# A change to a kernel

A Trainium2 kernel in raw Bass for eight cores. Each change is traced through the code before it is run; then its result is given, and at the end why.

## The inputs

From the reference program:

~~~python
kernel_name = 'mk_adj_resnorm_d2_adj_r2_579776'
_drawn_inputs = setup_inputs
def setup_inputs(seed: int=0):
    np.random.seed(seed)
    _w = jnp.asarray
    def _rec_inputs():
        import jax
        import jax.numpy as jnp
        _gk = jax.random.key(seed)
        x = 7.22e-05 + 1 * jax.random.normal(jax.random.fold_in(_gk, 1), (8, 1024, 256), jnp.float32)
        _w = (1.0 + jnp.arange(1024, dtype=jnp.float32)) ** (-0.5)
        _w = _w / _w.mean()
        _pij = jnp.clip(0.0078125 * _w[:, None] * _w[None, :], 0.0, 1.0)
        _a = jax.random.uniform(jax.random.fold_in(_gk, 2), (8, 1024, 1024)) < _pij
        _a = jnp.logical_or(_a, jnp.swapaxes(_a, -1, -2))
        _a = jnp.logical_or(_a, jnp.eye(1024, dtype=bool))
        _af = _a.astype(jnp.float32)
        _af = _af * jax.random.uniform(jax.random.fold_in(_gk, 3), (8, 1024, 1024), jnp.float32, 0.05, 1)
        adj = _af
        return (x, adj)
    x, adj = _rec_inputs()
    def _L0_gnn_setup():
        import jax, jax.numpy as jnp
        import numpy as np
        key = jax.random.key(seed)
        k1, k2, k3 = jax.random.split(key, 3)
        B, N, F, D = (8, 1024, 256, 256)
        x = jax.random.normal(k1, (B, N, F), dtype=jnp.float32)
        a = jax.random.uniform(k2, (B, N, N), dtype=jnp.float32)
        kernel = jax.random.normal(k3, (F, D), dtype=jnp.float32) * (1.0 / np.sqrt(F))
        return {'x': x, 'a': a, 'kernel': kernel}
    _L0_gnn_all = _L0_gnn_setup()
    _L0_gnn_in = {k: v for k, v in _L0_gnn_all.items() if k in ('kernel',)}
    del _L0_gnn_all
    def _L1_gnn_setup():
        import jax, jax.numpy as jnp
        import numpy as np
        EPS = 1e-06
        key = jax.random.key(seed)
        k1, k2, k3 = jax.random.split(key, 3)
        B, N, F, O = (8, 2048, 256, 256)
        x = jax.random.normal(k1, (B, N, F), dtype=jnp.float32)
        adj = jax.random.uniform(k2, (B, N, N), dtype=jnp.float32)
        W = jax.random.normal(k3, (O, 2 * F), dtype=jnp.float32) * (1.0 / np.sqrt(2 * F))
        return {'x': x, 'adj': adj, 'W': W}
    _L1_gnn_all = _L1_gnn_setup()
    _L1_gnn_in = {k: v for k, v in _L1_gnn_all.items() if k in ('W',)}
    del _L1_gnn_all
    return {'x': x, 'adj': adj, 'L0_gnn_kernel': _L0_gnn_in['kernel'], 'L1_gnn_W': _L1_gnn_in['W']}
def setup_inputs(seed=0):
    import zlib
    import numpy as np
    out = dict(_drawn_inputs(seed))
    spreads = {}
    factors = {}
    for name, (base, spread) in spreads.items():
        noise = np.random.default_rng([zlib.crc32(name.encode()), seed]).standard_normal(out[name].shape)
        drawn = base * np.exp(spread * noise) if base else spread * noise
        out[name] = jnp.asarray(drawn.astype(out[name].dtype))
    for name, factor in factors.items():
        out[name] = (out[name] * factor).astype(out[name].dtype)
    return out
~~~

## The kernel

This version passes the check below. Lines that stand in the diff are not repeated here, as marked.

~~~python
import concourse.bass as bass
from concourse import mybir
from contextlib import ExitStack
P = 128
def graph_layers(nc: bass.Bass, adjt: bass.AP, x: bass.AP, xt: bass.AP, k0: bass.AP, w1: bass.AP, out: bass.AP):
    fp32, fp16, bf16, u32 = mybir.dt.float32, mybir.dt.float16, mybir.dt.bfloat16, mybir.dt.uint32
    ALU = mybir.AluOpType
    ACT = mybir.ActivationFunctionType
    AX = mybir.AxisListType
    T = adjt.shape[0]
    F = x.shape[2]
    FT = F // P
    PIECES = xt.shape[0]
    PER = T // PIECES
    N = T * P
    LN_EPS = 1e-5
    DEG_EPS = 1e-6
    DOWN = 2.0 ** -13
    LEAST = 2.0 ** -20
    LEAST_Y = 2.0 ** -10
    EXPONENT = 0x7F800000
    X1_UP = 2.0 ** 11
    Z_DOWN = 2.0 ** -19
# ... lines 24 to 32 stand in the diff
            return ctx.enter_context(nc.sbuf_tensor(name, shape, dt))
        def ps(name):
            return ctx.enter_context(nc.psum_tensor(name, [P, 512], fp32))
        def sem(name):
            return ctx.enter_context(nc.semaphore(name))
        def sems(name, n):
            return [sem(f"{name}{i}") for i in range(n)]
# ... lines 40 to 46 stand in the diff
        x_in, x_up = sb("x_in", [P, T, F]), sb("x_up", [P, T, F])
# ... lines 48 to 54 stand in the diff
        x1t_h, x1t_l = sb("x1t_h", [P, T, FT, P], fp16), sb("x1t_l", [P, T, FT, P], fp16)
        u, v, pre1, res = sb("u", [P, T, F]), sb("v", [P, 2, F]), sb("pre1", [P, 2, F]), sb("res", [P, T, F])
        stats, moments = sb("stats", [P, 2, T, 6]), sb("moments", [P, 2, T, 2])
        last_stats = sb("last_stats", [P, 2, 6])
        std, rstd, less_mean = sb("std", [P, 2, T]), sb("rstd", [P, 2, T]), sb("less_mean", [P, T])
# ... lines 60 to 65 stand in the diff
        deg, deg_least, deg_q = sb("deg", [P, T]), sb("deg_least", [P, T]), sb("deg_q", [P, 1])
        deg_kept, deg_scaled, rdeg = sb("deg_kept", [P, T]), sb("deg_scaled", [P, T]), sb("rdeg", [P, T])
        agg_ps = [ps(f"agg_ps{i}") for i in range(3)]
        sum_ps = ps("sum_ps")
        tr_ps, uz_ps = [ps(f"tr_ps{i}") for i in range(2)], [ps(f"uz_ps{i}") for i in range(2)]
        y_banks = uz_ps + tr_ps
        k_ps, y_sum_ps, mask_ps = agg_ps[0], agg_ps[1], agg_ps[2]
        agg1_ps = [sum_ps, agg_ps[2], agg_ps[0], agg_ps[1]]
        LATE = len(agg1_ps)
        def pair(p):
            return slice(PER * p, PER * (p + 1))
        def y_pair(p):
            return y_banks[p][:].rearrange("p (t f) -> p t f", t=PER)
        def half(h):
            return slice(h * F // 2, (h + 1) * F // 2)
        def last_bank(h):
            return agg1_ps[(T - 1 + h) % LATE]
        def col(tile, c):
            return tile[:, c:c + 1]
        k_loaded, w_loaded, stored = sem("k_loaded"), sem("w_loaded"), sem("stored")
        xt_loaded, adj_loaded, x_loaded = sems("xt_loaded", PIECES), sems("adj_loaded", T), sems("x_loaded", 3)
        warm_ready, ident_zero, ident_ready, consts = sem("warm_ready"), sem("ident_zero"), sem("ident_ready"), sem("consts")
        k_mag_ready, k_top_done, k_top_ready, k_row_ready = sem("k_mag_ready"), sem("k_top_done"), sem("k_top_ready"), sem("k_row_ready")
        k_all_done, k_down_ready, y_sum_done, ys_ready = sem("k_all_done"), sem("k_down_ready"), sem("y_sum_done"), sem("ys_ready")
# ... lines 90 to 100 stand in the diff
        agg1_done, v_ready, pre1_ready, out_ready = sem("agg1_done"), sem("v_ready"), sem("pre1_ready"), sem("out_ready")
        stats_ready, moments_ready, std_ready, rstd_ready = (sems(n, 2) for n in ("stats_ready", "moments_ready", "std_ready", "rstd_ready"))
        X_PARTS = [(0, 2), (2, 4), (4, T)]
        X_PART_OF = [0, 0, 1, 1, 2, 2, 2, 2]
        STORES = [(0, T // 2), (T // 2, T - 2), (T - 2, T - 1), (T - 1, T)]
        block = ctx.enter_context(nc.Block())
        @block.sync
        def _(sp):
            def load_xt(p):
                sp.dma_start(xt_in[:, p], xt[p]).then_inc(xt_loaded[p], 16)
            def load_adj(i):
                sp.dma_start(adj_in[:, i], adjt[i]).then_inc(adj_loaded[i], 16)
            def load_x(part):
                first, end = X_PARTS[part]
                sp.dma_start(x_in[:, first:end], x[:, first:end]).then_inc(x_loaded[part], 16)
            sp.dma_start(k_in[:], k0).then_inc(k_loaded, 16)
            for p in range(PIECES):
                load_xt(p)
            load_adj(0)
            load_adj(1)
            load_x(0)
            load_adj(2)
            sp.dma_start(w_in[:], w1).then_inc(w_loaded, 16)
            load_adj(3)
            load_x(1)
            load_adj(4)
            load_adj(5)
            load_x(2)
            load_adj(6)
            load_adj(7)
            for first, end in STORES:
                sp.wait_ge(out_ready, end)
                sp.dma_start(out[:, first:end], res[:, first:end]).then_inc(stored, 16)
            sp.wait_ge(stored, 16 * len(STORES))
        @block.gpsimd
        def _(pool):
            nc.gpsimd.memset(ident[:], 0.0).then_inc(ident_zero, 1)
            pool.wait_ge(ident_zero, 1)
            nc.gpsimd.affine_select(out=ident[:], in_=ident[:], compare_op=ALU.not_equal, fill=1.0, base=0,
                                    pattern=[[-1, P]], channel_multiplier=1).then_inc(ident_ready, 1)
            nc.gpsimd.memset(ones_row[:], 1.0).then_inc(consts, 1)
            nc.gpsimd.memset(eps1[:], LN_EPS * X1_UP ** 2).then_inc(consts, 1)
            nc.gpsimd.memset(down[:], DOWN).then_inc(consts, 1)
            nc.gpsimd.memset(least[:], LEAST / P).then_inc(consts, 1)
# ... lines 145 to 179 stand in the diff
        def _(pe):
            def project_y(p):
                pe.wait_ge(xt_loaded[p], 16)
                for t in range(PER):
                    for k in range(FT):
                        last = nc.tensor.matmul(y_pair(p)[:, t], xt_in[:, p, k, t * P:(t + 1) * P], k_in[:, k],
                                                start=(k == 0), stop=(k == FT - 1))
                last.then_inc(y_done, 1)
            def sum_rows(i):
                pe.wait_ge(abs_ready, i // PER + 1)
                for k in range(FT):
                    last = nc.tensor.matmul(mask_ps[:, i:i + 1], xt_abs[:, i // PER, k, i % PER * P:(i % PER + 1) * P], ones[:, 0:1],
                                            start=(k == 0), stop=(k == FT - 1))
                last.then_inc(mask_done, 1)
# ... lines 194 to 229 stand in the diff
                last.then_inc(agg0_done, 1)
            def aggregate1(i, first=0, end=T):
# ... lines 232 to 240 stand in the diff
                for k in range(first, end):
                    if i < LATE:
                        pe.wait_ge(zl_ready, k + 1)
                    nc.tensor.matmul(bank[:, 0:F], adj_block(adj_h, i, k), z_h[:, k], start=(k == 0), stop=False)
                    nc.tensor.matmul(bank[:, 0:F], adj_block(adj_h, i, k), z_l[:, k], start=False, stop=False)
                    last = nc.tensor.matmul(bank[:, 0:F], adj_block(adj_l, i, k), z_h[:, k], start=False, stop=(k == T - 1))
                if end == T:
                    last.then_inc(agg1_done, 1)
            def aggregate1_last():
                i = T - 1
                for h in range(2):
                    bank = last_bank(h)[:, half(h)]
                    pe.wait_ge(v_ready, i + h - LATE + 1)
                    for k in range(T):
                        nc.tensor.matmul(bank, adj_block(adj_h, i, k), z_h[:, k, half(h)], start=(k == 0), stop=False)
                        nc.tensor.matmul(bank, adj_block(adj_h, i, k), z_l[:, k, half(h)], start=False, stop=False)
                        last = nc.tensor.matmul(bank, adj_block(adj_l, i, k), z_h[:, k, half(h)], start=False, stop=(k == T - 1))
                    last.then_inc(agg1_done, 1)
            def transpose_x1(i):
                pe.wait_ge(x1_ready, i + 1)
# ... lines 261 to 267 stand in the diff
            def project_uz(i):
                pe.wait_ge(x1tl_ready, i + 1)
                if i >= 2:
# ... lines 271 to 277 stand in the diff
                    nc.tensor.matmul(uz_ps[i % 2][:], x1t_l[:, i, k], w_h[:, k], start=False, stop=False)
                if i == 0:
                    pe.wait_ge(wl_ready, 1)
                for k in range(FT):
                    last = nc.tensor.matmul(uz_ps[i % 2][:], x1t_h[:, i, k], w_l[:, k], start=False, stop=(k == FT - 1))
                last.then_inc(uz_done, 1)
            pe.wait_ge(warm_ready, 1)
            for _ in range(WARM_UPS):
                nc.tensor.matmul(agg_ps[2][:, 0:2 * P], warm[:, 0:P], warm[:], start=True, stop=True)
            pe.wait_ge(k_loaded, 16)
            project_y(0)
            pe.wait_ge(ident_ready, 1)
# ... lines 290 to 296 stand in the diff
            pe.wait_ge(k_down_ready, 1)
            for p in range(PIECES):
                sum_x(p)
            nc.tensor.matmul(y_sum_ps[:, 0:1], down[:], least_y[:], start=False, stop=True).then_inc(y_sum_done, 1)
# ... lines 301 to 324 stand in the diff
                transpose_x1(i - 2)
                low_y_high(i)
            aggregate1(0, 0, 5)
            project_uz(T - 3)
            transpose_x1(T - 2)
            aggregate1(1, 0, 5)
            project_uz(T - 2)
            transpose_x1(T - 1)
# ... lines 333 to 342 stand in the diff
        @block.scalar
        def _(act):
            def abs_x(p):
                act.wait_ge(xt_loaded[p], 16)
                with nc.allow_low_precision("a bound from above that only sets a power of two"):
                    nc.scalar.activation(xt_abs[:, p], xt_in[:, p], ACT.Abs, accum_out=x_sums[:, p:p + 1]).then_inc(abs_ready, 1)
# ... lines 349 to 364 stand in the diff
                if layer == 0:
                    act.wait_ge(eps0_ready, i + 1)
                nc.scalar.activation(std[:, layer, i:i + 1], moments[:, layer, i, 1:2], ACT.Sqrt, bias=eps1[:] if layer else col(eps0, i),
                                     scale=1.0 if layer else 1.0 / X1_UP ** 2).then_inc(std_ready[layer], 1)
            def x1t_high(i):
                act.wait_ge(tr_done, i + 1)
                if i >= 2:
                    act.wait_ge(uz_done, i - 1)
                nc.scalar.activation(x1t_h[:, i].rearrange("p k m -> p (k m)"), tr_ps[i % 2][:, 0:F], ACT.Copy).then_inc(x1th_ready, 1)
            def take_z(i):
                act.wait_ge(uz_done, i + 1)
                nc.scalar.activation(z_h[:, i], uz_ps[i % 2][:, F:2 * F], ACT.Copy, scale=Z_DOWN).then_inc(zh_ready, 1)
            def take_u(i):
                if i == 0:
                    act.wait_ge(inv_w_ready, 1)
                act.wait_ge(zl_ready, i + 1)
                nc.scalar.activation(u[:, i], uz_ps[i % 2][:, 0:F], ACT.Copy, scale=inv_w[:]).then_inc(u_ready, 1)
            act.wait_ge(consts, 4)
            nc.scalar.activation(root_first[:], eps1[:], ACT.Sqrt)
            abs_x(0)
            abs_x(1)
# ... lines 386 to 406 stand in the diff
            take_z(T - 3)
            x1t_high(T - 2)
            take_u(T - 3)
            take_z(T - 2)
            x1t_high(T - 1)
            take_u(T - 2)
            take_z(T - 1)
            take_u(T - 1)
            for i in range(T):
# ... lines 416 to 448 stand in the diff
                dve.wait_ge(stats_ready[layer], T + 1 if halves else i + 1)
                nc.vector.bn_aggr(moments[:, layer, i], last_stats[:].rearrange("p h s -> p (h s)") if halves else stats[:, layer, i]).then_inc(moments_ready[layer], 1)
            def negate_mean(i):
                dve.wait_ge(moments_ready[0], i + 1)
                nc.vector.tensor_scalar(col(less_mean, i), moments[:, 0, i, 0:1], -1.0, None, ALU.mult).then_inc(less_ready, 1)
            def inverse_root(layer, i):
                dve.wait_ge(std_ready[layer], i + 1)
                nc.vector.reciprocal(rstd[:, layer, i:i + 1], std[:, layer, i:i + 1]).then_inc(rstd_ready[layer], 1)
            def norm1(i):
                dve.wait_ge(rstd_ready[1], i + 1)
# ... lines 459 to 464 stand in the diff
                nc.vector.tensor_tensor(x1t_l[:, i].rearrange("p k m -> p (k m)"), tr_ps[i % 2][:, 0:F],
                                        x1t_h[:, i].rearrange("p k m -> p (k m)"), ALU.subtract).then_inc(x1tl_ready, 1)
            def z_low(i):
# ... lines 468 to 482 stand in the diff
                dve.wait_ge(deg_step, 4)
                nc.vector.tensor_scalar(deg_scaled[:], deg[:], deg_q[:], None, ALU.mult).then_inc(deg_step, 1)
                dve.wait_ge(deg_step, 5)
                nc.vector.reciprocal(rdeg[:], deg_scaled[:]).then_inc(rdeg_ready, 1)
            def divide(i):
                if i == 0:
                    dve.wait_ge(rdeg_ready, 1)
                dve.wait_ge(u_ready, i + 1)
                dve.wait_ge(agg1_done, i + 1)
                nc.vector.scalar_tensor_tensor(v[:, i % 2], agg1_ps[i % LATE][:, 0:F], rdeg[:, i:i + 1], u[:, i],
                                               ALU.mult, ALU.add).then_inc(v_ready, 1)
            def residual(i):
                dve.wait_ge(v_ready, i + 1)
                nc.vector.scalar_tensor_tensor(pre1[:, i % 2], v[:, i % 2], 0.0, x1[:, i], ALU.max, ALU.add).then_inc(pre1_ready, 1)
            def divide_half(h):
                dve.wait_ge(u_ready, T)
                dve.wait_ge(agg1_done, T + h)
                nc.vector.scalar_tensor_tensor(v[:, (T - 1) % 2, half(h)], last_bank(h)[:, half(h)], rdeg[:, T - 1:T],
                                               u[:, T - 1, half(h)], ALU.mult, ALU.add).then_inc(v_ready, 1)
            def residual_half(h):
                dve.wait_ge(v_ready, T + h)
                nc.vector.scalar_tensor_tensor(pre1[:, (T - 1) % 2, half(h)], v[:, (T - 1) % 2, half(h)], 0.0, x1[:, T - 1, half(h)],
                                               ALU.max, ALU.add).then_inc(pre1_ready, 1)
            def sums_half(h):
                dve.wait_ge(pre1_ready, T + h)
                nc.vector.bn_stats(last_stats[:, h], pre1[:, (T - 1) % 2, half(h)]).then_inc(stats_ready[1], 1)
            nc.vector.memset(warm[:], 0.0).then_inc(warm_ready, 1)
            dve.wait_ge(k_loaded, 16)
            nc.vector.tensor_reduce(k_mag[:], k_in[:], AX.XY, ALU.max, apply_absolute_value=True).then_inc(k_mag_ready, 1)
            dve.wait_ge(k_top_done, 1)
            nc.vector.tensor_reduce(k_top[:], k_ps[0:1, 0:P], AX.X, ALU.max).then_inc(k_top_ready, 1)
            dve.wait_ge(k_top_ready, 1)
            dve.wait_ge(consts, 1)
# ... lines 516 to 554 stand in the diff
            norm0_first(T - 1)
            inverse_root(0, T - 1)
            z_low(T - 3)
            x1t_low(T - 2)
            inverse_degrees()
            z_low(T - 2)
            x1t_low(T - 1)
            z_low(T - 1)
            divide(0)
            residual(0)
            sums(1, 0)
            for i in range(1, T - 2):
                divide(i)
                variance(1, i - 1)
                residual(i)
                inverse_root(1, i - 1)
                sums(1, i)
                norm1(i - 1)
            i, last = T - 2, T - 1
            variance(1, i - 1)
            inverse_root(1, i - 1)
            norm1(i - 1)
            divide(i)
            residual(i)
            sums(1, i)
            divide_half(0)
            variance(1, i)
            residual_half(0)
            inverse_root(1, i)
            sums_half(0)
            divide_half(1)
            residual_half(1)
            sums_half(1)
            variance(1, last)
            norm1(i)
            inverse_root(1, last)
            norm1(last)
def kernel(x, adj, L0_gnn_kernel, L1_gnn_W):
    import numpy as np
    import concourse.bacc as bacc
    from concourse.bass_utils import run_bass_kernel_spmd
    x, adj, k0, w1 = (np.asarray(a) for a in (x, adj, L0_gnn_kernel, L1_gnn_W))
    B, N, F = x.shape
    T, FT = N // P, F // P
    PIECES = T // 2
    split = {
        "adjt": adj.reshape(B, T, P, T, P).transpose(0, 1, 4, 3, 2).reshape(B, T, P, T * P),
        "x": x.reshape(B, T, P, F).transpose(0, 2, 1, 3),
        "xt": x.reshape(B, PIECES, N // PIECES, FT, P).transpose(0, 1, 4, 3, 2),
    }
    shared = {
        "k0": k0.reshape(FT, P, F).transpose(1, 0, 2),
        "w1": w1.reshape(F, 2, FT, P).transpose(3, 2, 1, 0).reshape(P, FT, 2 * F),
    }
    split, shared = ({n: np.ascontiguousarray(a) for n, a in arrays.items()} for arrays in (split, shared))
    per_core = [{**{n: a[b] for n, a in split.items()}, **shared} for b in range(B)]
    nc = bacc.Bacc("TRN2", target_bir_lowering=False, num_devices=1)
    aps = {n: nc.dram_tensor(n, a.shape, mybir.dt.from_np(a.dtype), kind="ExternalInput").ap() for n, a in per_core[0].items()}
    out = nc.dram_tensor("out", (P, T, F), mybir.dt.float32, kind="ExternalOutput").ap()
    graph_layers(nc, aps["adjt"], aps["x"], aps["xt"], aps["k0"], aps["w1"], out)
    results = run_bass_kernel_spmd(nc, per_core, core_ids=list(range(B))).results
    return np.stack([r["out"].transpose(1, 0, 2).reshape(N, F) for r in results])
~~~

## The check

Each version is built for the chip and then run in the instruction-level simulator with its race detector on. The run must end, and the outputs must be finite and agree with the reference within bounds. A version can fail by a data race, a semaphore race, a deadlock, NaN or inf, wrong values, a read of memory that it has not written, or a refusal by the build. The simulator fills memory that was never written with NaN and refuses most reads of bytes that still belong to an earlier tile. The race detector takes semaphore waits and drains, with what follows from them, as order. Queue order serves between TensorE's matmuls and transposes, except in the row-tile case below; on another engine it does not order a compute instruction's write after an earlier compute instruction's read, whatever the distance. It also counts as data races, when nothing orders them, two engines on one PSUM bank and 32-partition quadrant, reads included; two matmuls from different row tiles of one tiling mode into one bank and quadrant; and two Pool instructions in which different Q7 cores both read or both write the same 16 partitions, the cores being counted from each operand's start partition. A wait on an engine's compute instruction covers its earlier compute instructions. Most reads of SBUF or PSUM bytes last written under another tensor's name are refused, padding included.

## Change 1, to the kernel above

~~~diff
--- before.py
+++ after.py
@@ -24,9 +24,7 @@
     MASKED = 2.0 ** 40
     WARM_UPS = 16
     assert T == 8 and PER == 2 and FT == 2
-    OF_ADJ, OF_W, COLUMNS = [0, 1, 2, 4, 5, 6, 7, 8], 3, 9
-    BATCHES = [(0, 1), (1, 1), (2, 1), (3, 2), (5, 1), (6, 1), (7, 1), (8, 1)]
-    WA3 = 3
+    OF_W, COLUMNS = T, T + 1
     ctx = ExitStack()
     with ctx:
         def sb(name, shape, dt=fp32):
@@ -40,7 +38,7 @@
         warm = sb("warm", [P, 2 * P], fp16)
         ident = sb("ident", [P, P])
         ones = sb("ones", [P, 1], bf16)
-        down, least, least_y = sb("down", [P, P], bf16), sb("least", [P, 2], bf16), sb("least_y", [P, 1], bf16)
+        down, least, least_y = sb("down", [P, P], bf16), sb("least", [P, 1], bf16), sb("least_y", [P, 1], bf16)
         ones_row = sb("ones_row", [1, P])
         k_in, w_in = sb("k_in", [P, FT, F]), sb("w_in", [P, FT, 2 * F])
         xt_in, xt_abs = sb("xt_in", [P, PIECES, FT, PER * P]), sb("xt_abs", [P, PIECES, FT, PER * P], bf16)
@@ -48,7 +46,7 @@
         adj_in = sb("adj_in", [P, T, N])
         adj_h, adj_l = sb("adj_h", [P, T, N], fp16), sb("adj_l", [P, T, N], fp16)
         w_h, w_l = sb("w_h", [P, FT, 2 * F], fp16), sb("w_l", [P, FT, 2 * F], fp16)
-        y = sb("y", [P, T, F])
+        y, rel0 = sb("y", [P, T, F + 2]), sb("rel0", [P, F])
         y_h, y_l = sb("y_h", [P, T, F + 2], fp16), sb("y_l", [P, T, F], fp16)
         z_h, z_l = sb("z_h", [P, T, F], fp16), sb("z_l", [P, T, F], fp16)
         pre0, x1 = sb("pre0", [P, T, F]), sb("x1", [P, T, F])
@@ -60,6 +58,7 @@
         eps1, root_first = sb("eps1", [P, 1]), sb("root_first", [P, 1])
         k_mag, k_top, k_row, k_down = sb("k_mag", [P, 1]), sb("k_top", [1, 1]), sb("k_row", [1, P]), sb("k_down", [P, P], bf16)
         x_sums, y_s, masked = sb("x_sums", [P, PIECES], bf16), sb("y_s", [P, 1]), sb("masked", [P, T])
+        kept0 = sb("kept0", [P, 1])
         mag = sb("mag", [P, COLUMNS], bf16)
         scale, inv_w = sb("scale", [P, COLUMNS]), sb("inv_w", [P, 1])
         up, eps0 = sb("up", [P, T]), sb("eps0", [P, T])
@@ -90,11 +89,12 @@
         yf_ready = sems("yf_ready", PIECES)
         abs_ready, mask_done, masked_ready = sem("abs_ready"), sem("mask_done"), sem("masked_ready")
         mag_ready, w_mag_ready = sems("mag_ready", T), sem("w_mag_ready")
-        sum_done, scale_ready = sems("sum_done", len(BATCHES)), sems("scale_ready", len(BATCHES))
+        sum_done, scale_ready = sems("sum_done", COLUMNS), sems("scale_ready", COLUMNS)
+        rel0_ready, kept0_ready = sem("rel0_ready"), sem("kept0_ready")
         up_ready, eps0_ready, xup_ready, inv_w_ready = sem("up_ready"), sem("eps0_ready"), sem("xup_ready"), sem("inv_w_ready")
         y_done, yh_ready, yl_ready = sem("y_done"), sem("yh_ready"), sem("yl_ready")
         adjh_ready, adjl_ready, wh_ready, wl_ready = sem("adjh_ready"), sem("adjl_ready"), sem("wh_ready"), sem("wl_ready")
-        agg0_done, pre0_ready, less_ready, x1_ready = sem("agg0_done"), sem("pre0_ready"), sem("less_ready"), sem("x1_ready")
+        agg0_done, pre0_first, pre0_ready, less_ready, x1_ready = sem("agg0_done"), sem("pre0_first"), sem("pre0_ready"), sem("less_ready"), sem("x1_ready")
         tr_done, x1th_ready, x1tl_ready = sem("tr_done"), sem("x1th_ready"), sem("x1tl_ready")
         uz_done, u_ready, zh_ready, zl_ready = sem("uz_done"), sem("u_ready"), sem("zh_ready"), sem("zl_ready")
         deg_kept_ready, deg_step, rdeg_ready = sem("deg_kept_ready"), sem("deg_step"), sem("rdeg_ready")
@@ -145,35 +145,35 @@
             nc.gpsimd.memset(least_y[:], LEAST_Y / P).then_inc(consts, 1)
             nc.gpsimd.memset(ones[:], 1.0).then_inc(consts, 1)
             nc.gpsimd.memset(y_h[:, :, F:F + 2], 1.0).then_inc(consts, 1)
-            def y_high(p):
-                pool.wait_ge(ys_ready, 1)
-                pool.wait_ge(yf_ready[p], 1)
-                nc.gpsimd.tensor_scalar(y_h[:, pair(p), 0:F], y[:, pair(p)], y_s[:], 1.0, ALU.mult, ALU.mult).then_inc(yh_ready, 1)
+            nc.gpsimd.memset(y[:, :, F:F + 2], 1.0).then_inc(consts, 1)
+            nc.gpsimd.memset(col(eps0, 0), LN_EPS / X1_UP ** 2).then_inc(eps0_ready, 1)
             def adj_high(i):
                 pool.wait_ge(scale_ready[i], 1)
-                nc.gpsimd.tensor_scalar(adj_h[:, i], adj_in[:, i], col(scale, OF_ADJ[i]), 1.0, ALU.mult, ALU.mult).then_inc(adjh_ready, 1)
-            def x_scaled(i):
-                nc.gpsimd.tensor_scalar(col(up, i), col(scale, OF_ADJ[i]), y_s[:], 1.0, ALU.mult, ALU.mult).then_inc(up_ready, 1)
-                pool.wait_ge(x_loaded[X_PART_OF[i]], 16)
-                pool.wait_ge(up_ready, i + 1)
-                nc.gpsimd.tensor_scalar(x_up[:, i], x_in[:, i], col(up, i), 1.0, ALU.mult, ALU.mult).then_inc(xup_ready, 1)
+                nc.gpsimd.tensor_scalar(adj_h[:, i], adj_in[:, i], col(scale, i), 1.0, ALU.mult, ALU.mult).then_inc(adjh_ready, 1)
+            def units(i):
+                nc.gpsimd.tensor_scalar(col(up, i), col(scale, i), y_s[:], 1.0, ALU.mult, ALU.mult).then_inc(up_ready, 1)
+                pool.wait_ge(up_ready, i)
                 nc.gpsimd.tensor_scalar(col(eps0, i), col(up, i), col(up, i), LN_EPS / X1_UP ** 2, ALU.mult, ALU.mult).then_inc(eps0_ready, 1)
+            def add_x_first():
+                pool.wait_ge(x_loaded[0], 16)
+                pool.wait_ge(rel0_ready, 1)
+                nc.gpsimd.tensor_tensor(pre0[:, 0], rel0[:], x_in[:, 0], ALU.add).then_inc(pre0_first, 1)
             def norm0(i):
                 pool.wait_ge(rstd_ready[0], i + 1)
                 pool.wait_ge(less_ready, i + 1)
                 nc.gpsimd.tensor_scalar(x1[:, i], pre0[:, i], col(less_mean, i), rstd[:, 0, i:i + 1], ALU.add, ALU.mult).then_inc(x1_ready, 1)
-            y_high(0)
-            y_high(1)
+            pool.wait_ge(ys_ready, 1)
+            adj_high(1)
+            units(1)
+            add_x_first()
+            adj_high(2)
+            units(2)
+            norm0(0)
+            for i in range(3, T):
+                adj_high(i)
+                units(i)
+                norm0(i - 2)
             adj_high(0)
-            y_high(2)
-            y_high(3)
-            x_scaled(0)
-            adj_high(1)
-            x_scaled(1)
-            for i in range(2, T):
-                adj_high(i)
-                x_scaled(i)
-                norm0(i - 2)
             norm0(T - 2)
             norm0(T - 1)
         @block.tensor
@@ -194,36 +194,44 @@
             def sum_x(p):
                 pe.wait_ge(abs_ready, p + 1)
                 nc.tensor.matmul(y_sum_ps[:, 0:1], k_down[:], x_sums[:, p:p + 1], start=(p == 0), stop=False)
-            def sum_magnitudes(b):
-                first, count = BATCHES[b]
-                pe.wait_ge(mag_ready[b], 1)
-                if b == WA3:
-                    pe.wait_ge(w_mag_ready, 1)
-                if b > 0:
-                    pe.wait_ge(scale_ready[b - 1], 1)
-                nc.tensor.matmul(sum_ps[:, first:first + count], down[:], mag[:, first:first + count], start=True, stop=False)
-                nc.tensor.matmul(sum_ps[:, first:first + count], down[:], least[:, 0:count], start=False, stop=True).then_inc(sum_done[b], 1)
+            def sum_magnitudes(c, ready, before=None):
+                pe.wait_ge(ready, 1)
+                if before is not None:
+                    pe.wait_ge(scale_ready[before], 1)
+                nc.tensor.matmul(col(sum_ps, c), down[:], col(mag, c), start=True, stop=False)
+                nc.tensor.matmul(col(sum_ps, c), down[:], least[:], start=False, stop=True).then_inc(sum_done[c], 1)
             def adj_block(part, i, k):
                 return part[:, i, k * P:(k + 1) * P]
-            def high_y_high(i, first=0, end=T):
+            def aggregate_plain(first, end):
                 if first == 0:
-                    pe.wait_ge(adjh_ready, i + 1)
-                    if i == 2:
-                        pe.wait_ge(masked_ready, 1)
-                    if i >= 3:
-                        pe.wait_ge(pre0_ready, i - 2)
-                        pe.wait_ge(deg_kept_ready, i - 2)
+                    pe.wait_ge(adj_loaded[0], 16)
                 for k in range(first, end):
-                    if i == 0 and k % PER == 0:
+                    if k % PER == 0:
+                        pe.wait_ge(yf_ready[k // PER], 1)
+                    last = nc.tensor.matmul(agg_ps[0][:, 0:F + 1], adj_block(adj_in, 0, k), y[:, k, 0:F + 1], start=(k == 0), stop=(k == T - 1))
+                if end == T:
+                    last.then_inc(agg0_done, 1)
+            def high_y_high(i):
+                pe.wait_ge(adjh_ready, i)
+                if i == 2:
+                    pe.wait_ge(masked_ready, 1)
+                if i == 3:
+                    pe.wait_ge(rel0_ready, 1)
+                    pe.wait_ge(deg_kept_ready, 1)
+                if i > 3:
+                    pe.wait_ge(pre0_ready, i - 3)
+                    pe.wait_ge(deg_kept_ready, i - 2)
+                for k in range(T):
+                    if i == 1 and k % PER == 0:
                         pe.wait_ge(yh_ready, k // PER + 1)
                     nc.tensor.matmul(agg_ps[i % 3][:, 0:F + 1], adj_block(adj_h, i, k), y_h[:, k, 0:F + 1], start=(k == 0), stop=False)
             def high_y_low(i):
                 for k in range(T):
-                    if i == 0 and k % PER == 0:
+                    if i == 1 and k % PER == 0:
                         pe.wait_ge(yl_ready, k // PER + 1)
                     nc.tensor.matmul(agg_ps[i % 3][:, 0:F], adj_block(adj_h, i, k), y_l[:, k], start=False, stop=False)
             def low_y_high(i):
-                pe.wait_ge(adjl_ready, i + 1)
+                pe.wait_ge(adjl_ready, i)
                 for k in range(T):
                     last = nc.tensor.matmul(agg_ps[i % 3][:, 0:F + 1], adj_block(adj_l, i, k), y_h[:, k, 0:F + 1],
                                             start=False, stop=(k == T - 1))
@@ -232,9 +240,10 @@
                 bank = agg1_ps[i % LATE]
                 if first == 0:
                     if i == 0:
-                        pe.wait_ge(scale_ready[T - 1], 1)
+                        pe.wait_ge(adjl_ready, T)
+                        pe.wait_ge(scale_ready[0], 1)
                     elif i < LATE:
-                        pe.wait_ge(pre0_ready, i + 5)
+                        pe.wait_ge(pre0_ready, i + 4)
                         pe.wait_ge(deg_kept_ready, i + 5)
                     else:
                         pe.wait_ge(v_ready, i - LATE + 1)
@@ -261,7 +270,7 @@
                 if i >= 2:
                     pe.wait_ge(x1tl_ready, i - 1)
                 else:
-                    pe.wait_ge(yf_ready[2 + i], 1)
+                    pe.wait_ge(yl_ready, 3 + i)
                 for k in range(FT):
                     last = nc.tensor.transpose(tr_ps[i % 2][:, k * P:(k + 1) * P], x1[:, i, k * P:(k + 1) * P], ident[:])
                 last.then_inc(tr_done, 1)
@@ -271,7 +280,7 @@
                     pe.wait_ge(u_ready, i - 1)
                     pe.wait_ge(zl_ready, i - 1)
                 else:
-                    pe.wait_ge(yf_ready[i], 1)
+                    pe.wait_ge(yl_ready, 1 + i)
                 pe.wait_ge(wh_ready, 1)
                 for k in range(FT):
                     nc.tensor.matmul(uz_ps[i % 2][:], x1t_h[:, i, k], w_h[:, k], start=(k == 0), stop=False)
@@ -290,7 +299,7 @@
             pe.wait_ge(k_mag_ready, 1)
             nc.tensor.transpose(k_ps[0:1, 0:P], k_mag[:], ident[:]).then_inc(k_top_done, 1)
             project_y(1)
-            pe.wait_ge(consts, 7)
+            pe.wait_ge(consts, 8)
             pe.wait_ge(k_row_ready, 1)
             nc.tensor.matmul(k_ps[:, P:2 * P], ones_row[:], k_row[:], start=True, stop=True).then_inc(k_all_done, 1)
             project_y(2)
@@ -301,24 +310,22 @@
             project_y(3)
             for i in range(T):
                 sum_rows(i)
-            sum_magnitudes(0)
-            high_y_high(0, 0, PER)
-            sum_magnitudes(1)
-            high_y_high(0, PER, T)
-            high_y_low(0)
-            low_y_high(0)
-            sum_magnitudes(2)
+            aggregate_plain(0, 6)
+            sum_magnitudes(1, mag_ready[1])
+            aggregate_plain(6, T)
             high_y_high(1)
+            sum_magnitudes(2, mag_ready[2], before=1)
             high_y_low(1)
             low_y_high(1)
-            sum_magnitudes(WA3)
+            sum_magnitudes(3, mag_ready[3], before=2)
             high_y_high(2)
+            sum_magnitudes(OF_W, w_mag_ready, before=3)
             high_y_low(2)
             transpose_x1(0)
             low_y_high(2)
             for i in range(3, T):
-                if i + 1 < T:
-                    sum_magnitudes(i + 1)
+                c = (i + 1) % T
+                sum_magnitudes(c, mag_ready[c], before=OF_W if i == 3 else i)
                 high_y_high(i)
                 project_uz(i - 3)
                 high_y_low(i)
@@ -333,10 +340,11 @@
             aggregate1(0, 5, 7)
             aggregate1(1, 5, 7)
             project_uz(T - 1)
-            aggregate1(2, 0, 7)
-            aggregate1(3, 0, 7)
-            for i in range(LATE):
-                aggregate1(i, T - 1, T)
+            aggregate1(2, 0, 5)
+            aggregate1(0, T - 1, T)
+            aggregate1(1, T - 1, T)
+            aggregate1(2, 5, T)
+            aggregate1(3)
             for i in range(LATE, T - 1):
                 aggregate1(i)
             aggregate1_last()
@@ -349,16 +357,29 @@
             def abs_adj(i):
                 act.wait_ge(adj_loaded[i], 16)
                 with nc.allow_low_precision("a bound from above that only sets a power of two"):
-                    nc.scalar.activation(adj_l[:, i].bitcast(bf16), adj_in[:, i], ACT.Abs, accum_out=col(mag, OF_ADJ[i])).then_inc(mag_ready[i], 1)
+                    nc.scalar.activation(adj_l[:, i].bitcast(bf16), adj_in[:, i], ACT.Abs, accum_out=col(mag, i)).then_inc(mag_ready[i], 1)
             def abs_w():
                 act.wait_ge(w_loaded, 16)
                 with nc.allow_low_precision("a bound from above that only sets a power of two"):
                     nc.scalar.activation(w_l[:].bitcast(bf16), w_in[:], ACT.Abs, accum_out=col(mag, OF_W)).then_inc(w_mag_ready, 1)
             def keep_y(p):
                 act.wait_ge(y_done, p + 1)
-                nc.scalar.activation(y[:, pair(p)], y_pair(p), ACT.Copy).then_inc(yf_ready[p], 1)
+                nc.scalar.activation(y[:, pair(p), 0:F], y_pair(p), ACT.Copy).then_inc(yf_ready[p], 1)
+            def y_high(p):
+                if p == 0:
+                    act.wait_ge(ys_ready, 1)
+                act.wait_ge(yf_ready[p], 1)
+                nc.scalar.activation(y_h[:, pair(p), 0:F], y[:, pair(p), 0:F], ACT.Copy, scale=y_s[:]).then_inc(yh_ready, 1)
+            def relu_first():
+                act.wait_ge(kept0_ready, 1)
+                act.wait_ge(agg0_done, 1)
+                nc.scalar.activation(rel0[:], agg_ps[0][:, 0:F], ACT.Relu, scale=kept0[:]).then_inc(rel0_ready, 1)
+            def x_scaled(i):
+                act.wait_ge(x_loaded[X_PART_OF[i]], 16)
+                act.wait_ge(up_ready, i)
+                nc.scalar.activation(x_up[:, i], x_in[:, i], ACT.Copy, scale=col(up, i)).then_inc(xup_ready, 1)
             def w_high():
-                act.wait_ge(scale_ready[WA3], 1)
+                act.wait_ge(scale_ready[OF_W], 1)
                 nc.scalar.activation(w_h[:], w_in[:], ACT.Copy, scale=col(scale, OF_W)).then_inc(wh_ready, 1)
             def root(layer, i):
                 act.wait_ge(moments_ready[layer], i + 1)
@@ -386,21 +407,28 @@
             keep_y(0)
             abs_x(2)
             abs_x(3)
-            abs_adj(0)
+            for p in range(PIECES):
+                y_high(p)
             abs_adj(1)
             abs_adj(2)
+            relu_first()
+            abs_adj(3)
+            x_scaled(1)
+            root(0, 0)
             abs_w()
-            abs_adj(3)
-            root(0, 0)
+            abs_adj(4)
+            x_scaled(2)
             w_high()
-            abs_adj(4)
+            root(0, 1)
             x1t_high(0)
-            root(0, 1)
             for i in range(3, T):
                 root(0, i - 1)
                 if i + 2 < T:
                     abs_adj(i + 2)
+                elif i + 2 == T:
+                    abs_adj(0)
                 take_z(i - 3)
+                x_scaled(i)
                 x1t_high(i - 2)
                 take_u(i - 3)
             root(0, T - 1)
@@ -416,33 +444,37 @@
                 root(1, i)
         @block.vector
         def _(dve):
-            def set_scale(b):
-                first, count = BATCHES[b]
-                dve.wait_ge(sum_done[b], 1)
-                nc.vector.tensor_scalar(scale[:, first:first + count].bitcast(u32), sum_ps[:, first:first + count].bitcast(u32), EXPONENT, EXPONENT,
-                                        ALU.bitwise_and, ALU.bitwise_xor).then_inc(scale_ready[b], 1)
+            def set_scale(c):
+                dve.wait_ge(sum_done[c], 1)
+                nc.vector.tensor_scalar(col(scale, c).bitcast(u32), col(sum_ps, c).bitcast(u32), EXPONENT, EXPONENT,
+                                        ALU.bitwise_and, ALU.bitwise_xor).then_inc(scale_ready[c], 1)
             def keep_y(p):
                 dve.wait_ge(y_done, p + 1)
-                nc.vector.tensor_copy(y[:, pair(p)], y_pair(p)).then_inc(yf_ready[p], 1)
+                nc.vector.tensor_copy(y[:, pair(p), 0:F], y_pair(p)).then_inc(yf_ready[p], 1)
             def y_low(p):
                 dve.wait_ge(yh_ready, p + 1)
-                nc.vector.scalar_tensor_tensor(y_l[:, pair(p)], y[:, pair(p)], y_s[:], y_h[:, pair(p), 0:F],
+                nc.vector.scalar_tensor_tensor(y_l[:, pair(p)], y_pair(p), y_s[:], y_h[:, pair(p), 0:F],
                                                ALU.mult, ALU.subtract).then_inc(yl_ready, 1)
             def adj_low(i):
-                dve.wait_ge(adjh_ready, i + 1)
-                nc.vector.scalar_tensor_tensor(adj_l[:, i], adj_in[:, i], col(scale, OF_ADJ[i]), adj_h[:, i],
+                dve.wait_ge(adjh_ready, i if i else T)
+                nc.vector.scalar_tensor_tensor(adj_l[:, i], adj_in[:, i], col(scale, i), adj_h[:, i],
                                                ALU.mult, ALU.subtract).then_inc(adjl_ready, 1)
             def w_low():
                 dve.wait_ge(wh_ready, 1)
                 nc.vector.scalar_tensor_tensor(w_l[:], w_in[:], col(scale, OF_W), w_h[:], ALU.mult, ALU.subtract).then_inc(wl_ready, 1)
             def add_x(i):
-                if i == 0:
+                if i == 1:
                     dve.wait_ge(masked_ready, 1)
                 dve.wait_ge(agg0_done, i + 1)
-                dve.wait_ge(xup_ready, i + 1)
+                dve.wait_ge(xup_ready, i)
                 nc.vector.scalar_tensor_tensor(pre0[:, i], agg_ps[i % 3][:, 0:F], col(masked, i), x_up[:, i], ALU.max, ALU.add).then_inc(pre0_ready, 1)
             def sums(layer, i):
-                dve.wait_ge((pre0_ready, pre1_ready)[layer], i + 1)
+                if layer == 1:
+                    dve.wait_ge(pre1_ready, i + 1)
+                elif i == 0:
+                    dve.wait_ge(pre0_first, 1)
+                else:
+                    dve.wait_ge(pre0_ready, i)
                 nc.vector.bn_stats(stats[:, layer, i], pre1[:, i % 2] if layer else pre0[:, i]).then_inc(stats_ready[layer], 1)
             def variance(layer, i):
                 halves = (layer, i) == (1, T - 1)
@@ -459,6 +491,8 @@
                 nc.vector.tensor_scalar(res[:, i], pre1[:, i % 2], moments[:, 1, i, 0:1], rstd[:, 1, i:i + 1], ALU.subtract, ALU.mult).then_inc(out_ready, 1)
             def keep_degree(i):
                 dve.wait_ge(agg0_done, i + 1)
+                if i == 0:
+                    dve.wait_ge(rel0_ready, 1)
                 nc.vector.tensor_copy(deg_kept[:, i:i + 1], agg_ps[i % 3][:, F:F + 1]).then_inc(deg_kept_ready, 1)
             def x1t_low(i):
                 dve.wait_ge(x1th_ready, i + 1)
@@ -468,15 +502,16 @@
                 dve.wait_ge(zh_ready, i + 1)
                 nc.vector.scalar_tensor_tensor(z_l[:, i], uz_ps[i % 2][:, F:2 * F], Z_DOWN, z_h[:, i], ALU.mult, ALU.subtract).then_inc(zl_ready, 1)
             def norm0_first(i):
-                add_x(i)
-                keep_degree(i)
+                if i:
+                    add_x(i)
+                    keep_degree(i)
                 sums(0, i)
                 variance(0, i)
                 negate_mean(i)
             def inverse_degrees():
                 nc.vector.tensor_scalar(deg_q[:], col(scale, OF_W), Z_DOWN, None, ALU.mult).then_inc(deg_step, 1)
-                for first, end in ((0, 3), (3, T)):
-                    nc.vector.tensor_scalar(deg_least[:, first:end], scale[:, OF_ADJ[first]:OF_ADJ[end - 1] + 1], DEG_EPS, None, ALU.mult).then_inc(deg_step, 1)
+                nc.vector.tensor_scalar(deg_least[:], scale[:, 0:T], DEG_EPS, None, ALU.mult).then_inc(deg_step, 1)
+                nc.vector.tensor_scalar(col(deg_kept, 0), col(deg_kept, 0), col(scale, 0), None, ALU.mult).then_inc(deg_step, 1)
                 dve.wait_ge(deg_kept_ready, T)
                 dve.wait_ge(deg_step, 3)
                 nc.vector.tensor_tensor(deg[:], deg_kept[:], deg_least[:], ALU.max).then_inc(deg_step, 1)
@@ -516,39 +551,39 @@
             nc.vector.tensor_scalar(k_row[:], ones_row[:], k_top[:], None, ALU.mult).then_inc(k_row_ready, 1)
             dve.wait_ge(k_all_done, 1)
             nc.vector.tensor_scalar(k_down[:], k_ps[:, P:2 * P], DOWN, None, ALU.mult).then_inc(k_down_ready, 1)
+            dve.wait_ge(consts, 8)
             keep_y(1)
-            keep_y(2)
             dve.wait_ge(y_sum_done, 1)
             nc.vector.tensor_scalar(y_s[:].bitcast(u32), y_sum_ps[:, 0:1].bitcast(u32), EXPONENT, EXPONENT,
                                     ALU.bitwise_and, ALU.bitwise_xor).then_inc(ys_ready, 1)
+            keep_y(2)
             y_low(0)
-            set_scale(0)
             keep_y(3)
             y_low(1)
+            y_low(2)
             dve.wait_ge(mask_done, T)
             nc.vector.tensor_scalar(masked[:], mask_ps[:, 0:T], 0.0, MASKED, ALU.is_le, ALU.mult).then_inc(masked_ready, 1)
-            adj_low(0)
+            nc.vector.tensor_scalar(kept0[:], mask_ps[:, 0:1], 0.0, None, ALU.is_gt).then_inc(kept0_ready, 1)
+            y_low(3)
             set_scale(1)
-            y_low(2)
-            y_low(3)
             adj_low(1)
+            keep_degree(0)
             set_scale(2)
             norm0_first(0)
+            set_scale(3)
             adj_low(2)
-            set_scale(WA3)
             inverse_root(0, 0)
+            set_scale(OF_W)
             norm0_first(1)
+            adj_low(3)
+            inverse_root(0, 1)
             w_low()
             nc.vector.reciprocal(inv_w[:], col(scale, OF_W)).then_inc(inv_w_ready, 1)
             x1t_low(0)
-            adj_low(3)
-            inverse_root(0, 1)
             for i in range(3, T):
-                if i + 1 < T:
-                    set_scale(i + 1)
+                set_scale((i + 1) % T)
                 norm0_first(i - 1)
-                if i + 1 < T:
-                    adj_low(i + 1)
+                adj_low((i + 1) % T)
                 inverse_root(0, i - 1)
                 z_low(i - 3)
                 x1t_low(i - 2)
~~~

### Trace

1. The hunks in order.
 - Constants: `OF_ADJ`, `BATCHES` and `WA3` go. `OF_W, COLUMNS = T, T + 1` makes 8 and 9.
 - `least` shrinks to [P,1]. `y` becomes [P,T,F+2]. `rel0` and `kept0` are new.
 - Semaphores: nine each of `sum_done` and `scale_ready`, plus `rel0_ready`, `kept0_ready` and `pre0_first`.
 - Pool: memsets of `y[:, :, F:F + 2]` and eps0 column 0. `y_high` and `x_scaled` leave; `units`, `add_x_first` and a new order (block 0 last) come in.
 - TensorE: per-column `sum_magnitudes`, fp32 `aggregate_plain` for row block 0 in agg_ps[0], shifted counts, new `yl_ready` guards, `consts` 8, a reordered tail.
 - ScalarE: `y_high`, `relu_first`, `x_scaled`, and `abs_adj(0)` late.
 - VectorE: `y_low` reads PSUM, per-column scales, `kept0`, shifted counts, `deg_kept` column 0 rescaled, a new order.

2. Space and legality. Named per-partition sizes are adj 64 KiB, x 16, y 8, y_h/y_l 8, z 8, pre0/x1 16, x1t 8, u/res 16, v/pre1 4, xt 12 and k/w 10, about 170 KiB. The growth is near 1.1 KiB, far from 208. `y_low` takes one PSUM tensor (`y_pair(p)`) and one SBUF tensor, which is allowed. New Pool operands are all SBUF. `aggregate_plain` writes 257 fp32 columns, inside one bank.

3. `consts`: ones_row, eps1, down, least, least_y, ones, the y_h columns and the y columns make 8. TensorE waits 8 before any read of `y[:, k, 0:F + 1]`. The eps0 memset increments `eps0_ready` instead. `units(1..7)` adds 7, and `root(0, i)` waits i+1, so 1 through 8 match.

4. Does ScalarE's `keep_y(0)` race with Pool's memset of `y[:, :, F:F + 2]`? ScalarE waited only `consts` 4, so nothing orders the two. The first writes columns 0..255 of blocks 0 and 1, the second columns 256..257. No byte is shared. For y_h, ScalarE's `ys_ready` wait follows VectorE's `dve.wait_ge(consts, 8)`, so that pair is ordered as well.

5. y banks. `y_low(p)` keeps reading uz_ps0, uz_ps1, tr_ps0 and tr_ps1. `project_uz(0)` and `(1)` wait `yl_ready` 1 and 2. `transpose_x1(0)` and `(1)` wait 3 and 4. Each covers the reader of its bank. ScalarE's `keep_y(0)` on uz_ps0 precedes `y_low(0)` through `yf_ready[0]` and `yh_ready`, so no collision arises there. The VectorE write of `y_s` is ordered with its `y_low` read through `ys_ready` and `yh_ready`.

6. agg_ps[0]. `aggregate_plain` starts after `k_down_ready`, the last k_ps reader. Its readers are `relu_first` on ScalarE and `keep_degree(0)` on VectorE, the latter with `dve.wait_ge(rel0_ready, 1)`, so they do not overlap. The next writer, `high_y_high(3)`, waits `rel0_ready` and `deg_kept_ready` 1.

7. agg_ps[2] holds mask_ps. `kept0` reads it after `masked`, yet `high_y_high(2)` waits only `masked_ready`. Could the write overtake that read? It also waits `adjh_ready` 2. Pool's `adj_high(2)` waits `scale_ready[2]`, incremented by VectorE after `kept0`. A wait on that instruction covers earlier ones, so the read is ordered.

8. sum_ps. Column order is 1, 2, 3, 8, 4, 5, 6, 7, 0. The `before` values are none, 1, 2, 3, 8, 4, 5, 6, 7: always the column just read by VectorE. `start=True` clears bits, not data, and each column is read before the next start anyway. `aggregate1(0)` reuses the bank after `scale_ready[0]`.

9. Counts for aggregated banks. `pre0_ready` now counts add_x(1..7), total 7. `high_y_high(4)` needs tile 1: `pre0_ready` 1, `deg_kept_ready` 2. `high_y_high(7)` needs tile 4: 4 and 5. `aggregate1(1)` takes agg_ps[2], tile 5: 5 and 6. `aggregate1(3)` takes agg_ps[1], tile 7: 7 and 8. All agree with i-3, i-2, i+4 and i+5.

10. First progress. VectorE does keep_y(1), y_s, keep_y(2), y_low(0), keep_y(3), then the other y_lows around the mask. ScalarE `y_high(3)` needs only `yf_ready[3]`, so it reaches `abs_adj(1)` and TensorE passes column 1. VectorE `set_scale(1)` releases Pool `adj_high(1)`, then `adj_low(1)`. TensorE finishes `agg0_done` 1 before `high_y_high(1)`. ScalarE runs `relu_first` after `abs_adj(2)`. Pool adds x, and VectorE `sums(0, 0)` gets `pre0_first`.

11. Around the W scale: is there a cycle? `set_scale(3)` needs `abs_adj(3)`, which precedes `root(0, 0)`. `inverse_root(0, 0)` needs that root, whose moments came from `norm0_first(0)`. `set_scale(OF_W)` needs `abs_w`, after the root. `norm0_first(1)` needs xup 1 and `agg0_done` 2, and `low_y_high(1)` waits only `adjl_ready` 1. `adj_low(3)` needs `adj_high(3)`, behind `norm0(0)`, whose rstd is already issued. `w_high` and `root(0, 1)` follow. No cycle.

12. Middle trip i=5. ScalarE `root(0, 4)` needs `norm0_first(4)` and `eps0_ready` 5. That add needs `agg0_done` 5 and `xup_ready` 4, given by `x_scaled(4)` in the previous trip. `adj_low(6)` waits `adjh_ready` 6; Pool's adj_high(6) follows `norm0(3)`, whose rstd came in VectorE trip 4. Closed.

13. Last trip i=7. `abs_adj(0)` ran in ScalarE trip 6. TensorE issues column 0 first, and `set_scale(0)` follows. Pool does adj_high(7), units(7), norm0(5), adj_high(0). VectorE `adj_low(0)` waits `adjh_ready` 8 (`i if i else T`). norm0(5) needs rstd 6, issued in trip 6. TensorE's `low_y_high(7)` needs only `adjl_ready` 7, while `aggregate1(0)` waits 8. No wait depends on itself.

14. Tail. Pieces of tiles 0, 1 and 2 cover k ranges 0-5, 5-7, 7-8 or 0-5, 5-8, with start only at k=0 and separate banks. `agg1_done` comes in order 0, 1, 2, 3. `zl_ready` 8 comes from `z_low(T - 1)`, ahead of the first `divide`. `aggregate1(4)` still waits `v_ready` 1.

15. Values. Tile 0 stays unscaled: rel0 = relu(kept0·agg), plus x. eps0 is LN_EPS/X1_UP² and the root scales the variance by 1/X1_UP², matching the other tiles with up = 1. Layer 1 uses scaled adj_h and adj_l for block 0, and `deg_kept` column 0 is multiplied by `col(scale, 0)`. The `deg_step` increments are 3, then 4 and 5, as waited.

16. Same-engine reads in `inverse_degrees`. scale column 0 is ordered through `adjh_ready` 8, since Pool waited `scale_ready[0]`. `deg_kept` column 0 is ordered through `high_y_high(3)`, which waits `deg_kept_ready` 1, and `agg0_done` 4, which VectorE waited. Columns 1..7 wait `deg_kept_ready` T before the max.

17. No fault was found. The riskiest new access is the `kept0` read of mask_ps, closed by `pool.wait_ge(scale_ready[i], 1)` ahead of `adjh_ready` 2. The `keep_y(0)` write beside the ones columns is unordered but disjoint. The forecast is that the version passes.

Verdict before the run: it passes the check (chance of passing: 83 in 100).

### Result

The version passed the check.

## Why change 1 passed

A near version deadlocked:

~~~text
DeadlockException: Deadlock detected!
simulate(): machine quiescent with 10 timeline(s) still parked — deadlock:
  Core 0: DVE waits for PL, PL waits for DVE.
  Core 0: DVE is stuck at I-1196 (TensorScalarPtr, kernel.py:460): adjh_ready (Sem173) is 7 and must be >= 8. PL I-155 (TensorScalarPtr, kernel.py:152) would add 1, but comes 2 instructions after I-152, where PL is stuck.
  Core 0: PL is stuck at I-152 (EventSemaphore, just before kernel.py:164): rstd_ready0 (Sem202) is 6 and must be >= 7. DVE I-1198 (Reciprocal, kernel.py:488) would add 1, but comes 1 instruction after I-1196, where DVE is stuck; 1 more instruction would add to it.
[cut]
~~~

From that version to this one:

~~~diff
--- before.py
+++ after.py
@@ -174,6 +174,6 @@
                 units(i)
                 norm0(i - 2)
+            adj_high(0)
             norm0(T - 2)
-            adj_high(0)
             norm0(T - 1)
         @block.tensor
~~~

The change moves row block 0 to the end of the scaled blocks, so the last trip couples two in-order queues. In VectorE trip i=7, `set_scale((i + 1) % T)` handles column 0. Then `adj_low((i + 1) % T)` waits `adjh_ready` for 8, and only afterwards does `inverse_root(0, i - 1)` produce the seventh `rstd_ready[0]`.

Pool's loop ends with `adj_high(7)`, `units(7)` and `norm0(5)`, which leaves `adjh_ready` at 7. The next line, `adj_high(0)`, needs only `scale_ready[0]`, already supplied by `set_scale(0)`. It brings the count to 8 and frees `adj_low(0)`, then `inverse_root(0, 6)`, then `norm0(T - 2)`.

The near version had `norm0(T - 2)` before `adj_high(0)`. Pool stopped at I-152 with `rstd_ready0` at 6 of 7, while VectorE stopped at I-1196 with `adjh_ready` at 7 of 8. Each missing increment (Pool's I-155 and VectorE's I-1198) lay behind its own engine's stuck wait. The message names both halves of the cycle, and the hunk is exactly that swap.

The deciding rule comes from the code and the message: an increment queued behind a blocked wait on its own engine cannot be issued.

On a chip. No chip run of this version is shown, and a pass in the simulator leaves that open.

The trace in hindsight. The forecast was right. Step 13 decided it: it puts `adj_high(0)` directly after `norm0(5)`, whose sixth rstd comes from VectorE trip 6, and matches `adj_low(0)` to `adjh_ready` 8. It did not spell out that `norm0(6)` needs rstd 7, issued only after `adj_low(0)`, and step 17 named the `kept0` read as riskiest instead.

One phrase is false, in step 7: `high_y_high(2)` "waits only `masked_ready`". It first waits `adjh_ready` for 2, as the step's next sentence says. The other recounted numbers hold.

The pass settles, for the simulator, the unordered but disjoint `keep_y(0)` write of step 4 and the `kept0` order of step 7. No step rested on a left-out line.

To carry over. When a block is moved to the end of one engine's loop, write out the last trip on both in-order queues, and check that each increment the other engine waits for comes before any wait that needs that engine's later work.
